# Start of the expert stage: ScalarE's shortening of the up-projection weights, and the split of weight cuts between GpSimd and VectorE

A Trainium2 kernel in raw Bass, reviewed for correctness before it was run.

## The reference

~~~python
import numpy as np
import jax
import jax.numpy as jnp
def _softmax(x, axis=-1):
    return jax.nn.softmax(x, axis=axis)
def _gelu(x):
    return jax.nn.gelu(x, approximate=True)
def _silu(x):
    return jax.nn.silu(x)
def _sigmoid(x):
    return jax.nn.sigmoid(x)
def _layernorm(x, axis=-1, eps=1e-05):
    m = jnp.mean(x, axis=axis, keepdims=True)
    v = jnp.var(x, axis=axis, keepdims=True)
    return (x - m) / jnp.sqrt(v + eps)
def _scatter_add(tgt, idx, src, axis=0):
    return tgt.at[idx].add(src)
def _segment_sum(src, seg, n):
    return jax.ops.segment_sum(src, seg, n)
kernel_name = 'mk_vit_tower_cls_d1_tok_img1024_r4_82cc04'
def setup_inputs(seed: int=0):
    np.random.seed(seed)
    _w = jnp.asarray
    def _rec_inputs():
        import jax
        import jax.numpy as jnp
        _rk = jax.random.key(seed)
        x = 7.22013e-05 + 1.00017 * jax.random.normal(jax.random.fold_in(_rk, 1), (8, 1, 512, 256), jnp.float32)
        cls_tok = 0.02 * jax.random.normal(jax.random.fold_in(_rk, 5), (1, 1, 256), jnp.float32)
        return (x, cls_tok)
    x, cls_tok = _rec_inputs()
    def _L0_tok_setup():
        import jax, jax.numpy as jnp
        import numpy as np
        import math
        EMBED_DIM = 256
        NUM_HEADS = 16
        HEAD_DIM = EMBED_DIM // NUM_HEADS
        INPUT_DIM = 256
        key = jax.random.key(seed)
        k_x, k_wqkv, k_wout = jax.random.split(key, 3)
        x = jax.random.normal(k_x, (4, 1, 512, INPUT_DIM), dtype=jnp.float32)
        def xavier(k, shape):
            fan_out, fan_in = shape
            bound = math.sqrt(6.0 / (fan_in + fan_out))
            return jax.random.uniform(k, shape, jnp.float32, -bound, bound)
        w_qkv = xavier(k_wqkv, (3 * EMBED_DIM, INPUT_DIM))
        b_qkv = jnp.zeros((3 * EMBED_DIM,), jnp.float32)
        w_out = xavier(k_wout, (EMBED_DIM, EMBED_DIM))
        b_out = jnp.zeros((EMBED_DIM,), jnp.float32)
        return {'x': x, 'w_qkv': w_qkv, 'b_qkv': b_qkv, 'w_out': w_out, 'b_out': b_out}
    _L0_tok_all = _L0_tok_setup()
    _L0_tok_in = {k: v for k, v in _L0_tok_all.items() if k in ('w_qkv', 'b_qkv', 'w_out', 'b_out')}
    del _L0_tok_all
    def _L0_attn_setup():
        import jax, jax.numpy as jnp
        import numpy as np
        BATCH, SEQ, D_MODEL, STATE_DIM = (8, 512, 256, 256)
        def _cayley_circulant_eigenvalues(a_params, n):
            half_n = n // 2
            a_full = jnp.zeros((n,), dtype=a_params.dtype)
            a_full = a_full.at[1:half_n].set(a_params[:half_n - 1])
            a_full = a_full.at[half_n + 1:].set(-a_params[:half_n - 1][::-1])
            omega = jnp.fft.fft(a_full).imag
            w2 = omega * omega
            denom = 1.0 + w2
            return ((1.0 - w2) / denom + 1j * (-2.0 * omega / denom)).astype(jnp.complex64)
        key = jax.random.key(seed)
        k1, k2, k3, k4 = jax.random.split(key, 4)
        u = jax.random.normal(k1, (BATCH, SEQ, D_MODEL), dtype=jnp.float32)
        a_params = jax.random.normal(k2, (STATE_DIM // 2,), dtype=jnp.float32) * 0.1
        B_w = jax.random.normal(k3, (STATE_DIM, D_MODEL), dtype=jnp.float32) / np.sqrt(D_MODEL).astype(np.float32)
        C_w = jax.random.normal(k4, (D_MODEL, STATE_DIM), dtype=jnp.float32) / np.sqrt(STATE_DIM).astype(np.float32)
        D = jnp.zeros((D_MODEL,), dtype=jnp.float32)
        return {'u': u, 'a_params': a_params, 'B_w': B_w, 'C_w': C_w, 'D': D}
    _L0_attn_all = _L0_attn_setup()
    _L0_attn_in = {k: v for k, v in _L0_attn_all.items() if k in ('a_params', 'B_w', 'C_w', 'D')}
    del _L0_attn_all
    def _L0_ffn_setup():
        import jax, jax.numpy as jnp
        import numpy as np
        B, S, H, I, E_ROUTED, TOP_K = (8, 512, 256, 512, 8, 2)
        def _expert(x, Wg, Wu, Wd):
            return jax.nn.silu(x @ Wg.T) * (x @ Wu.T) @ Wd.T
        key = jax.random.key(seed)
        ks = jax.random.split(key, 9)
        s = 0.02
        return {'x': jax.random.normal(ks[0], (B, S, H), dtype=jnp.float32), 'Wg_s': jax.random.normal(ks[1], (I, H), dtype=jnp.float32) * s, 'Wu_s': jax.random.normal(ks[2], (I, H), dtype=jnp.float32) * s, 'Wd_s': jax.random.normal(ks[3], (H, I), dtype=jnp.float32) * s, 'Wg': jax.random.normal(ks[4], (E_ROUTED, I, H), dtype=jnp.float32) * s, 'Wu': jax.random.normal(ks[5], (E_ROUTED, I, H), dtype=jnp.float32) * s, 'Wd': jax.random.normal(ks[6], (E_ROUTED, H, I), dtype=jnp.float32) * s, 'Wr': jax.random.normal(ks[7], (E_ROUTED, H), dtype=jnp.float32) * s, 'rb': jnp.zeros((E_ROUTED,), dtype=jnp.float32)}
    _L0_ffn_all = _L0_ffn_setup()
    _L0_ffn_in = {k: v for k, v in _L0_ffn_all.items() if k in ('Wg_s', 'Wu_s', 'Wd_s', 'Wg', 'Wu', 'Wd', 'Wr', 'rb')}
    del _L0_ffn_all
    return {'x': x, 'cls_tok': cls_tok, 'L0_tok_w_qkv': _L0_tok_in['w_qkv'], 'L0_tok_b_qkv': _L0_tok_in['b_qkv'], 'L0_tok_w_out': _L0_tok_in['w_out'], 'L0_tok_b_out': _L0_tok_in['b_out'], 'L0_attn_a_params': _L0_attn_in['a_params'], 'L0_attn_B_w': _L0_attn_in['B_w'], 'L0_attn_C_w': _L0_attn_in['C_w'], 'L0_attn_D': _L0_attn_in['D'], 'L0_ffn_Wg_s': _L0_ffn_in['Wg_s'], 'L0_ffn_Wu_s': _L0_ffn_in['Wu_s'], 'L0_ffn_Wd_s': _L0_ffn_in['Wd_s'], 'L0_ffn_Wg': _L0_ffn_in['Wg'], 'L0_ffn_Wu': _L0_ffn_in['Wu'], 'L0_ffn_Wd': _L0_ffn_in['Wd'], 'L0_ffn_Wr': _L0_ffn_in['Wr'], 'L0_ffn_rb': _L0_ffn_in['rb']}
def reference(x, cls_tok, L0_tok_w_qkv, L0_tok_b_qkv, L0_tok_w_out, L0_tok_b_out, L0_attn_a_params, L0_attn_B_w, L0_attn_C_w, L0_attn_D, L0_ffn_Wg_s, L0_ffn_Wu_s, L0_ffn_Wd_s, L0_ffn_Wg, L0_ffn_Wu, L0_ffn_Wd, L0_ffn_Wr, L0_ffn_rb):
    import jax
    import jax.numpy as jnp
    def _L0_tok_ref(x, w_qkv, b_qkv, w_out, b_out):
        import jax, jax.numpy as jnp
        import numpy as np
        import math
        EMBED_DIM = 256
        NUM_HEADS = 16
        HEAD_DIM = EMBED_DIM // NUM_HEADS
        INPUT_DIM = 256
        B, y, S, _ = x.shape
        qkv = jnp.einsum('bysd,ed->byse', x, w_qkv) + b_qkv
        qkv = qkv.reshape(B, S, NUM_HEADS, 3 * HEAD_DIM).transpose(0, 2, 1, 3)
        q, k, v = jnp.split(qkv, 3, axis=-1)
        logits = jnp.einsum('bhqd,bhkd->bhqk', q, k) / math.sqrt(HEAD_DIM)
        attn = jax.nn.softmax(logits, axis=-1)
        vals = jnp.einsum('bhqk,bhkd->bhqd', attn, v)
        vals = vals.transpose(0, 2, 1, 3).reshape(B, S, EMBED_DIM)
        return jnp.einsum('bse,oe->bso', vals, w_out) + b_out
    def _L0_attn_ref(u, a_params, B_w, C_w, D):
        import jax, jax.numpy as jnp
        import numpy as np
        BATCH, SEQ, D_MODEL, STATE_DIM = (8, 512, 256, 256)
        def _cayley_circulant_eigenvalues(a_params, n):
            half_n = n // 2
            a_full = jnp.zeros((n,), dtype=a_params.dtype)
            a_full = a_full.at[1:half_n].set(a_params[:half_n - 1])
            a_full = a_full.at[half_n + 1:].set(-a_params[:half_n - 1][::-1])
            omega = jnp.fft.fft(a_full).imag
            w2 = omega * omega
            denom = 1.0 + w2
            return ((1.0 - w2) / denom + 1j * (-2.0 * omega / denom)).astype(jnp.complex64)
        n = B_w.shape[0]
        lambdas = _cayley_circulant_eigenvalues(a_params, n)
        Bu = jnp.einsum('bsd,nd->bsn', u, B_w)
        def step(h, bu_t):
            Wh = jnp.fft.ifft(lambdas * jnp.fft.fft(h.astype(jnp.float32))).real.astype(h.dtype)
            h_new = Wh + bu_t
            return (h_new, h_new)
        h0 = jnp.zeros((u.shape[0], n), dtype=u.dtype)
        _, hs = jax.lax.scan(step, h0, jnp.swapaxes(Bu, 0, 1))
        y = jnp.einsum('sbn,dn->bsd', hs, C_w) + D * u
        return y
    def _L0_ffn_ref(x, Wg_s, Wu_s, Wd_s, Wg, Wu, Wd, Wr, rb):
        import jax, jax.numpy as jnp
        import numpy as np
        B, S, H, I, E_ROUTED, TOP_K = (8, 512, 256, 512, 8, 2)
        def _expert(x, Wg, Wu, Wd):
            return jax.nn.silu(x @ Wg.T) * (x @ Wu.T) @ Wd.T
        shared = _expert(x, Wg_s, Wu_s, Wd_s)
        logits = jnp.einsum('bsh,eh->bse', x, Wr) + rb
        probs = jax.nn.sigmoid(logits)
        scores, idx = jax.lax.top_k(probs, TOP_K)
        cw = (jax.nn.one_hot(idx, E_ROUTED, dtype=x.dtype) * scores[..., None]).sum(-2)
        out = shared
        for e in range(E_ROUTED):
            out = out + cw[..., e:e + 1] * _expert(x, Wg[e], Wu[e], Wd[e])
        return out
    h = _L0_tok_ref(x, L0_tok_w_qkv, L0_tok_b_qkv, L0_tok_w_out, L0_tok_b_out)
    h = jnp.concatenate([jnp.broadcast_to(cls_tok, (h.shape[0], 1, h.shape[2])), h], axis=1)
    h = h + _L0_attn_ref(_layernorm(h, axis=-1), L0_attn_a_params, L0_attn_B_w, L0_attn_C_w, L0_attn_D)
    h = h + _L0_ffn_ref(_layernorm(h, axis=-1), L0_ffn_Wg_s, L0_ffn_Wu_s, L0_ffn_Wd_s, L0_ffn_Wg, L0_ffn_Wu, L0_ffn_Wd, L0_ffn_Wr, L0_ffn_rb)
    return h
_drawn_inputs = setup_inputs
def setup_inputs(seed=0):
    import zlib
    import numpy as np
    out = dict(_drawn_inputs(seed))
    spreads = {'L0_tok_b_qkv': (0.0, 0.1),
     'L0_tok_b_out': (0.0, 0.1),
     'L0_attn_D': (0.0, 0.8),
     'L0_ffn_rb': (0.0, 0.8)}
    factors = {'L0_ffn_Wg_s': 8.0,
     'L0_ffn_Wu_s': 8.0,
     'L0_ffn_Wd_s': 8.0,
     'L0_ffn_Wg': 8.0,
     'L0_ffn_Wu': 8.0,
     'L0_ffn_Wd': 8.0,
     'L0_ffn_Wr': 8.0}
    for name, (base, spread) in spreads.items():
        noise = np.random.default_rng([zlib.crc32(name.encode()), seed]).standard_normal(out[name].shape)
        drawn = base * np.exp(spread * noise) if base else spread * noise
        out[name] = jnp.asarray(drawn.astype(out[name].dtype))
    for name, factor in factors.items():
        out[name] = (out[name] * factor).astype(out[name].dtype)
    return out
~~~

## The kernel before

This version passed the check below.

Parts that the change does not touch are left out, as marked.

~~~python
from contextlib import ExitStack
import numpy as np
import concourse.bass as bass
from concourse import mybir
FP32 = mybir.dt.float32
BF16 = mybir.dt.bfloat16
I32 = mybir.dt.int32
U32 = mybir.dt.uint32
ALU = mybir.AluOpType
ACT = mybir.ActivationFunctionType
AX = mybir.AxisListType
P = 128
B, S, D = 8, 512, 256
DC = D // P
TT = S // P
H, HD = 16, 16
G = 4
NG = H // G
PARTS = 3
Q_PART = (0, 0, 0, 1, 1, 2)
K_PART = (0, 1, 2, 0, 1, 0)
KROWS = HD * len(Q_PART)
SROWS = KROWS + PARTS
VW = 2 * HD
E = 8
F = 512
FC = F // P
T1 = S + 1
ROWS = B * T1
CAP = (ROWS + P - 1) // P
RING = 8
TILES = -(-((2 * ROWS + E * (P - 1)) // P) // RING) * RING
SPARE = TILES - 2 * ROWS // P
SLOTS = (E * CAP + SPARE) * P
EPS = 1e-5
# ... lines 36 to 41 left out
def places(nc, ctx):
    def sb(name, shape, dtype):
        return ctx.enter_context(nc.sbuf_tensor(name, shape, dtype))
    def pb(name, shape, dtype):
        return ctx.enter_context(nc.psum_tensor(name, shape, dtype))
    def sem(name):
        return ctx.enter_context(nc.semaphore(name))
# ... lines 49 to 236 left out
LOADS = 2 * len(Q_PART) + 1
# ... lines 238 to 263 left out
def stage_attention(nc, mem, dram):
    ident, identb = mem["ident"], mem["identb"]
    with ExitStack() as ctx:
# ... lines 267 to 300 left out
        LAST = B - 1
# ... lines 302 to 368 left out
        EARLY_PV = ((), (0, 1), (2,), (3, 4), (5,), (6, 7))
        LATE_PV = ((), (8, 9), (10, 11), (12,), (13, 14), (15,))
# ... lines 371 to 428 left out
                        score_by_query(b2, g2, j)
                    if j == 10 and prev:
                        turn_heads(bp, gp, next_max)
                    if 2 <= j < 8 and prev:
                        add_pv(bp, gp, LATE_PV[j - 2])
                    if j >= 10:
                        add_pv(b, g, EARLY_PV[j - 10])
            for g in range(2):
                pe.wait_ge(unit_in[g], 16 * LOADS)
                for k in range(G * TT):
                    score_by_query(0, g, k)
                    if g == 1 and k == 3:
                        turn_max(0, 0)
            for g in range(NG):
                unit(0, g)
            with pe.Fori(1, LAST) as b:
                for g in range(NG):
                    unit(b, g)
            for g in range(NG):
                unit(LAST, g)
            add_pv(LAST, NG - 1, range(8, 16))
            turn_heads(LAST, NG - 1, False)
        @block.vector
        def _(dve):
            def take_max(b, g, n):
                u = NG * b + g
                if n == 0 and not (isinstance(u, int) and u < 2):
                    dve.wait_ge(max_split, 4 * (u - 1))
                dve.wait_ge(query_scored, u * G * TT + 2 * n + 2)
                dve.tensor_reduce(neg_max[:, g % 2, 2 * n:2 * n + 2], by_query[:, 2 * (n % 2):2 * (n % 2) + 2, :], AX.X,
                                  ALU.max, negate=True).then_inc(max_taken, 1)
            def normalise(b, g):
                u = NG * b + g
                cols = turned[:, :].rearrange("p (t h w) -> p t h w", t=TT, h=G)
                dve.wait_ge(heads_turned, u + 1)
                dve.reciprocal(row_sum[:, :, :], cols[:, :, :, HD]).then_inc(sum_inv, 1)
                dve.wait_ge(sum_inv, u + 1)
                if g == 0:
                    dve.wait_ge(heads_stored, 16 * b)
                dve.tensor_tensor(heads[:, :, G * HD * g:G * HD * (g + 1)].rearrange("p t (h w) -> p t h w", h=G),
                                  cols[:, :, :, 0:HD],
                                  row_sum[:, :, :].unsqueeze(3).to_broadcast([P, TT, G, HD]),
                                  ALU.mult).then_inc(heads_done, 1)
            def unit(b, g):
                b2, g2 = b + (g + 2) // NG, (g + 2) % NG
                ahead = not (isinstance(b2, int) and b2 > LAST)
                prev = not (isinstance(b, int) and b == 0 and g == 0)
                for n in range(G * TT // 2):
                    if ahead:
                        take_max(b2, g2, n)
                    if n == 5 and prev:
                        normalise(*before(b, g))
            for g in range(2):
                for n in range(G * TT // 2):
                    take_max(0, g, n)
            for g in range(NG):
                unit(0, g)
            with dve.Fori(1, LAST) as b:
                for g in range(NG):
                    unit(b, g)
            for g in range(NG):
                unit(LAST, g)
            normalise(LAST, NG - 1)
        @block.scalar
        def _(act):
            def copy_max(b, g):
                u = NG * b + g
                act.wait_ge(max_turned, u + 1)
                if not (isinstance(u, int) and u < 1):
                    bp, gp = before(b, g)
                    act.wait_ge(max_in[gp], 16 * bp + 16)
                act.activation(max_rows[:, :], turned_max[0:PARTS * G * TT, :], ACT.Copy).then_inc(max_copied, 1)
            def exponentials(b, g, j):
                act.wait_ge(key_scored, G * TT * (NG * b + g) + j + 1)
                act.activation(probs[:, key_tile(j) // 2 * G + j // 2 % G, j % 2, :], by_key[:, j % 2, :], ACT.Exp,
                               scale=float(HD) ** -0.5).then_inc(exp_done[j % 2], 1)
            def copy_pv(b, g):
                act.wait_ge(unit_used[g], b + 1)
                act.wait_ge(heads_turned, NG * b + g)
                act.activation(heads_T[:, :], pv[:, :], ACT.Copy).then_inc(pv_copied, 1)
            def unit(b, g):
                b1, g1 = b + (g + 1) // NG, (g + 1) % NG
                for j in range(G * TT):
                    exponentials(b, g, j)
                    if j == 5 and not (isinstance(b1, int) and b1 > LAST):
                        copy_max(b1, g1)
                    if j == 8 and not (isinstance(b, int) and b == 0 and g == 0):
                        copy_pv(*before(b, g))
            copy_max(0, 0)
            for g in range(NG):
                unit(0, g)
            with act.Fori(1, LAST) as b:
                for g in range(NG):
                    unit(b, g)
            for g in range(NG):
                unit(LAST, g)
            copy_pv(LAST, NG - 1)
def top_two(dve, link, mem, probs, t):
    iota = mem["iota_e"][:, :].unsqueeze(1).to_broadcast([P, t, E])
    eq, key, least = mem["eq"][:, 0:t, :], mem["key"][:, 0:t, :], mem["least"][:, 0:t]
    for n in range(2):
        best, hot = mem["best"][:, 0:t, n], mem["hot"][:, 0:t, n, :]
        link(dve.tensor_reduce(best, probs, AX.X, ALU.max))
        link(dve.tensor_tensor(eq, probs, best.unsqueeze(2).to_broadcast([P, t, E]), ALU.is_equal))
        link(dve.tensor_scalar(eq, eq, -float(E), None, ALU.mult))
        link(dve.tensor_tensor(key, eq, iota, ALU.add))
        link(dve.tensor_reduce(least, key, AX.X, ALU.min))
        link(dve.tensor_tensor(hot, key, least.unsqueeze(2).to_broadcast([P, t, E]), ALU.is_equal))
        if n == 0:
            link(dve.tensor_scalar(key, hot, -4.0, None, ALU.mult))
            link(dve.tensor_tensor(probs, probs, key, ALU.add))
TOP_STEPS = 14
def slot_rows(dve, link, mem, t, row_id):
    pos, picked, slot_f = mem["pos"][:, 0:t, :], mem["eq"][:, 0:t, :], mem["slot_f"]
    for n in range(2):
        link(dve.tensor_tensor(picked, mem["hot"][:, 0:t, n, :], pos, ALU.mult))
        link(dve.tensor_reduce(slot_f[:, 0:t, n], picked, AX.X, ALU.add))
        link(dve.tensor_copy(mem["pay"][:, 0:t, n, 0], row_id))
        link(dve.tensor_copy(mem["pay"][:, 0:t, n, 1].bitcast(FP32), mem["best"][:, 0:t, n]))
SLOT_STEPS = 8
POOL_CUTS = ((0, 1, 2), (8, 11, 14))
DVE_CUTS = ((3, 4), (5, 6, 7, 9, 10, 12, 13, 15))
def shorten_weights(act, mem, n):
    w, part = (mem[("wg_" if n < E else "wu_") + name] for name in ("e", "short"))
    act.activation(short(part[:, n % E, :, :]), w[:, n % E, :, :], ACT.Copy).then_inc(mem["ev_cut"]["shortened"], 1)
def cut_weights(eng, mem, n):
    w, part, rest = (mem[("wg_" if n < E else "wu_") + name] for name in ("e", "short", "rest"))
    eng.wait_ge(mem["ev_cut"]["shortened"], n + 1)
    return eng.tensor_tensor(short(rest[:, n % E, :, :]), w[:, n % E, :, :], part[:, n % E, :, :], ALU.subtract)
def stage_mix(nc, mem, dram):
    ident = mem["ident"]
    with ExitStack() as ctx:
        sb, pb, sem = places(nc, ctx)
        heads = mem["heads_in"]
        h, u, ud = (mem["mix_" + n] for n in ("h", "u", "ud"))
        by_feature = "p (c t) n -> p c (t n)"
        heads_T, u_T, state, hidden = (mem["mix_" + n][:, :, :].rearrange(by_feature, c=DC)
                                       for n in ("heads_T", "u_T", "state", "hidden"))
        h2 = sb("mix_h2", [P, 2, TT, D], FP32)
        u2_T = sb("mix_u2_T", [P, DC, S], FP32)
        back = sb("mix_back", [P, 4, S], FP32)
        gate = sb("mix_gate", [P, FC, S], FP32)
        act_T = sb("mix_act_T", [P, FC, S], FP32)
        stats = sb("mix_stats", [P, TT, 6], FP32)
        mv = sb("mix_mv", [P, TT, 2], FP32)
        rstd = sb("mix_rstd", [P, TT], FP32)
        probs = sb("mix_probs", [P, TT, E], FP32)
        for name, shape in (("counts", [P, E]), ("need", [P, E]), ("ends", [P, E]), ("tile_f", [P, 2, TILES])):
            mem[name] = sb(name, shape, FP32)
        chosen = sb("mix_chosen", [P, TT + 1, E], BF16)
        cls_moments = sb("cls_moments", [P, 2, 6], FP32)
        cls_mv = sb("cls_mv", [P, 2, 2], FP32)
        cls_rstd = sb("cls_rstd", [P, 2], FP32)
        cls_probs = sb("cls_probs", [P, 1, E], FP32)
        cls_h = mem["cls_h"][:, :]
        cls_u, cls_ud, cls_u2 = (h2[:, 1, n, :] for n in range(3))
        cls_u_T, cls_state, cls_u2_T = gate[:, 0:2, P:2 * P], gate[:, 2:4, P:2 * P], gate[:, 0:2, 2 * P:3 * P]
        cls_gate, cls_act_T = gate[:, :, 0:P], act_T[:, :, 0:P]
        turn = pb("mix_turn", [P, DC, S], FP32)
        made = pb("mix_made", [P, 2, S], FP32)
        pairs = pb("mix_pairs", [P, 2, 2, S], FP32)
        cls_ps = [pairs[:, n // 2, n % 2, :] for n in range(4)]
        names = ("heads_in heads_turned hT_copied out_made h_done stats1 pow1 u_done ud_done u_turned uT_copied "
                 "bu_made state_done y_made h2_done stats2 pow2 u2_done u2_turned u2T_copied logits_made "
                 "logits_biased sigmoid chosen_done counts_made counts_read slots_ready slots_out "
                 "gate_made gate_done act_done down_made acc_done u2_stored "
                 "cls_stats cls_pow cls_u cls_turned cls_copied cls_bu cls_y cls_h2 cls_logits cls_biased cls_sigmoid "
                 "cls_up cls_silu cls_act cls_down cls_done cls_slots cls_stored "
                 "cls_steps tile_steps scatter_begun stats_ready ln_steps scan_steps top_steps slot_steps")
        ev = {n: sem("mix_" + n) for n in names.split()}
        ev["acc_stored"] = mem["acc_stored"]
        block = ctx.enter_context(nc.Block())
        cos, sin = mem["cos"][:, 1:T1], mem["sin"][:, 1:T1]
        out_rows = dram["out"]
        def batches(eng, step):
            step(0, 0, False, True, True)
            with eng.Fori(0, (B - 2) // 2) as i:
                for par in range(2):
                    step(2 * i + par + 1, 1 - par, True, True, True)
            step(B - 1, 1, True, True, False)
            step(B, 0, True, False, False)
        @block.sync
        def _(sp):
            def step(b, par, prev, this, nxt):
                if nxt:
                    sp.wait_ge(mem["heads_stored"], 16 * B)
                    sp.wait_ge(ev["heads_turned"], b + 1)
                    sp.dma_start(heads[:, :, :].rearrange("p t n -> p (t n)"),
                                 dram["heads"][bass.ds(b + 1, 1), :, :].rearrange("b p n -> p (b n)")
                                 ).then_inc(ev["heads_in"], 16)
                if not prev:
                    for name, rows, done in (("x_rows", cls_u2, "cls_h2"), ("out", cls_h, "cls_done")):
                        sp.wait_ge(ev[done], 2 if name == "x_rows" else 1)
                        sp.dma_start(dram[name][0:ROWS, :].rearrange("(b t) n -> b t n", t=T1)[:, 0, :],
                                     rows[0:B, :]).then_inc(ev["cls_stored"], 16)
                if this:
                    for name in ("wg_e", "wu_e", "wd_e"):
                        sp.dma_start(mem[name][:, bass.ds(b, 1), :, :], dram[name][:, bass.ds(b, 1), :, :]
                                     ).then_inc(mem["experts_in"], 16)
                    sp.wait_ge(ev["u2_done"], b + 1)
                    sp.dma_start(dram["x_rows"][bass.ds(T1 * b + 1, S), :].rearrange("(t p) n -> p t n", p=P),
                                 u[:, :, :]).then_inc(ev["u2_stored"], 16)
                if prev:
                    sp.wait_ge(ev["acc_done"], 2 * b)
                    sp.dma_start(out_rows[bass.ds(T1 * b - T1 + 1, S), :].rearrange("(t p) n -> p t n", p=P),
                                 h2[:, 1 - par, :, :]).then_inc(ev["acc_stored"], 16)
            batches(sp, step)
            sp.wait_ge(ev["u2_stored"], 16 * B)
        @block.gpsimd
        def _(pool):
            def inverse_deviation(b, which):
                pool.wait_ge(ev[f"stats{which}"], b + 1)
                pool.tensor_tensor(rstd[:, :], mv[:, :, 1], mem["minus_half"][:, 0:TT], ALU.pow).then_inc(ev[f"pow{which}"], 1)
            def step(b, par, prev, this, nxt):
                if this:
                    pool.wait_ge(ev["u_done"], b + 1)
                    pool.tensor_tensor(ud[:, :, :], u[:, :, :], mem["d_row"][:, :].unsqueeze(1).to_broadcast([P, TT, D]),
                                       ALU.mult).then_inc(ev["ud_done"], 1)
                    pool.wait_ge(ev["ud_done"], 2 * b + 1)
                    if prev:
                        pool.wait_ge(ev["acc_stored"], 16 * (b - 1))
                        pool.wait_ge(ev["cls_stored"], 32)
                    pool.tensor_tensor(h2[:, par, :, :], ud[:, :, :], h[:, :, :], ALU.add).then_inc(ev["ud_done"], 1)
                    inverse_deviation(b, 2)
                if not prev:
                    pool.wait_ge(ev["cls_slots"], 1)
                    for n in range(2):
                        pool.indirect_dma_start(
                            out=dram["table"], in_=mem["pay"][:, 0, n, :], in_offset=None,
                            out_offset=bass.IndirectOffsetOnAxis(ap=mem["slot_i"][:, 0, n:n + 1].bitcast(U32), axis=0)
                        ).then_inc(ev["slots_out"], 16)
                if prev:
                    pool.wait_ge(ev["slots_ready"], b)
                    pool.sem_inc(ev["scatter_begun"])
                    for t in range(TT):
                        for n in range(2):
                            pool.indirect_dma_start(
                                out=dram["table"], in_offset=None, in_=mem["pay"][:, t, n, :],
                                out_offset=bass.IndirectOffsetOnAxis(
                                    ap=mem["slot_i"][:, t, n:n + 1].bitcast(U32), axis=0)).then_inc(ev["slots_out"], 16)
                if nxt:
                    inverse_deviation(b + 1, 1)
                if not this:
                    for n in POOL_CUTS[0]:
                        cut_weights(pool, mem, n).then_inc(mem["ev_cut"]["pool"], 1)
                        pool.wait_ge(mem["ev_cut"]["pool"], n + 1)
# ... lines 675 to 870 left out
        def _(dve):
# ... lines 872 to 917 left out
            def step(b, par, prev, this, nxt):
                scan = chain(dve, ev["scan_steps"], 7 * b)
                if prev:
# ... lines 921 to 928 left out
                    if not this:
                        cut_weights(dve, mem, DVE_CUTS[0][0]).then_inc(mem["ev_cut"]["dve"], 1)
                if this:
                    dve.wait_ge(ev["bu_made"], b + 1)
# ... lines 933 to 950 left out
                if prev:
                    shared_act(b - 1, 2)
                    if not this:
                        cut_weights(dve, mem, DVE_CUTS[0][1]).then_inc(mem["ev_cut"]["dve"], 1)
                    shared_act(b - 1, 3)
                    if this:
# ... lines 957 to 1050 left out
def stage_experts(nc, mem, dram):
    ident = mem["ident"]
    R = RING
    X = 4
    with ExitStack() as ctx:
# ... lines 1056 to 1078 left out
        LOOPS = TILES // R
        @block.sync
        def _(sp):
            def load_slot(i, r):
                q = sp.value_load(tile_i[0:1, 0, bass.ds(R * i + r, 1)], min_val=0, max_val=SLOTS // P - 1)
                sp.dma_start(slot[:, r, :], dram["table"][bass.ds(q * P, P), :]).then_inc(slot_in[r], 16)
            for r in range(R):
                load_slot(0, r)
            with sp.Fori(0, LOOPS - 1) as i:
                for r in range(R):
                    sp.wait_ge(y_added, 16 * (R * i + r + 1))
                    load_slot(i + 1, r)
            sp.wait_ge(y_added, 16 * TILES)
        @block.gpsimd
        def _(pool):
            def gather(i, r):
                pool.wait_ge(slot_in[r % R], 16 * (i + r // R) + 16)
                if not (isinstance(i, int) and i == 0 and r < X):
                    pool.wait_ge(ev["x_turned"], R * i + r - X + 1)
                pool.sem_inc(ev["dma_begun"])
                pool.indirect_dma_start(
                    out=x_in[:, r % X, :], out_offset=None, in_=dram["x_rows"],
                    in_offset=bass.IndirectOffsetOnAxis(ap=slot[:, r % R, 0:1].bitcast(U32), axis=0)
                ).then_inc(x_gathered[r % X], 16)
            def add(i, r):
                pool.wait_ge(ev["y_done"], R * i + r + 1)
                pool.wait_ge(y_added, 16 * (R * i + r))
                pool.sem_inc(ev["dma_begun"])
                pool.indirect_dma_start(
                    out=dram["out"], in_=y[:, r % 2, :], in_offset=None, compute_op=ALU.add,
                    out_offset=bass.IndirectOffsetOnAxis(ap=slot[:, r, 0:1].bitcast(U32), axis=0)
                ).then_inc(y_added, 16)
            pool.wait_ge(mem["acc_stored"], 16 * B)
            for r in range(X):
                gather(0, r)
            for n in POOL_CUTS[1]:
                cut_weights(pool, mem, n).then_inc(mem["ev_cut"]["pool"], 1)
                pool.wait_ge(mem["ev_cut"]["pool"], len(POOL_CUTS[0]) + POOL_CUTS[1].index(n) + 1)
            with pool.Fori(0, LOOPS - 1) as i:
                for r in range(R):
                    add(i, r)
                    gather(i, r + X)
            for r in range(R):
                add(LOOPS - 1, r)
                if r < R - X:
                    gather(LOOPS - 1, r + X)
        @block.tensor
        def _(pe):
            def turn_x(i, r):
                t = R * i + r
                pe.wait_ge(x_gathered[r % X], 16 * (R // X * i + r // X) + 16)
                pe.wait_ge(ev["x_cut"], t)
                for c in range(DC):
                    mm = pe.transpose(ps_x[:, c * P:(c + 1) * P], x_in[:, r % X, c * P:(c + 1) * P], ident[:, :])
                mm.then_inc(ev["x_turned"], 1)
            def up(t, par, which, e):
                w = (wg_short, wg_rest) if which == 0 else (wu_short, wu_rest)
                if which == 0:
                    pe.wait_ge(ev["x_cut"], t + 1)
                    if not (isinstance(t, int) and t == 0):
                        pe.wait_ge(ev["acts_done"], t - 1)
                for c in range(DC):
                    mm = split_products(pe, ps_up[:, par, which, :], (x_T[:, par, c, :], x_rest[:, par, c, :]),
                                        [part[:, bass.ds(e, 1), c, :] for part in w], start=(c == 0), stop=(c == DC - 1))
                mm.then_inc(ev["gate_made" if which == 0 else "up_made"], 1)
            def turn_acts(t, par):
                pe.wait_ge(ev["acts_done"], t + 1)
                pe.wait_ge(ev["aT_copied"], t)
                for m in range(FC):
                    mm = pe.transpose(ps_a[:, m * P:(m + 1) * P], acts[:, par, m * P:(m + 1) * P], ident[:, :])
                mm.then_inc(ev["acts_turned"], 1)
            def down(i, r, e):
                pe.wait_ge(ev["aT_copied"], R * i + r + 1)
                pe.wait_ge(ev["y_done"], R * i + max(r - 1, 0))
                for m in range(FC):
                    mm = pe.matmul(ps_y[:, r % 2, 0:D], acts_T[:, m, :], mem["wd_e"][:, bass.ds(e, 1), m, :],
                                   start=(m == 0), stop=(m == FC - 1))
                mm.then_inc(ev["down_made"], 1)
            def expert(t):
                return pe.value_load(tile_i[0:1, 1, bass.ds(t, 1)], min_val=0, max_val=E - 1)
            pe.wait_ge(mem["experts_in"], 16 * 3 * E)
            for t in range(2):
                turn_x(0, t)
            pe.wait_ge(mem["ev_cut"]["dve"], sum(map(len, DVE_CUTS)))
            pe.wait_ge(mem["ev_cut"]["pool"], sum(map(len, POOL_CUTS)))
            first = expert(0)
            for which in range(2):
                up(0, 0, which, first)
            def body(i, last):
                for r in range(R):
                    t, par = R * i + r, r % 2
                    more = not (last and r == R - 1)
                    if more:
                        following = expert(t + 1)
                        up(t + 1, 1 - par, 0, following)
                    turn_acts(t, par)
                    if not (last and r >= R - 2):
                        turn_x(i, r + 2)
                    if more:
                        up(t + 1, 1 - par, 1, following)
                    down(i, r, expert(t))
            with pe.Fori(0, LOOPS - 1) as i:
                body(i, False)
            body(LOOPS - 1, True)
        @block.scalar
        def _(act):
            def silu(t, par):
                act.wait_ge(ev["gate_made"], t + 1)
                if not (isinstance(t, int) and t == 0):
                    act.wait_ge(ev["acts_done"], t - 1)
                act.activation(gate[:, par, :], ps_up[:, par, 0, :], ACT.Silu).then_inc(ev["silu"], 1)
            def body(i, last):
                for r in range(R):
                    t, par = R * i + r, r % 2
                    if not (last and r == R - 1):
                        silu(t + 1, 1 - par)
                    act.wait_ge(ev["acts_turned"], t + 1)
                    act.wait_ge(ev["down_made"], t)
                    act.activation(acts_T[:, :, :], ps_a[:, :].rearrange("p (m n) -> p m n", m=FC),
                                   ACT.Copy).then_inc(ev["aT_copied"], 1)
            act.wait_ge(mem["acc_stored"], 16 * B)
            for n in range(E, 2 * E):
                shorten_weights(act, mem, n)
            silu(0, 0)
            with act.Fori(0, LOOPS - 1) as i:
                body(i, False)
            body(LOOPS - 1, True)
        @block.vector
        def _(dve):
            def copy_x(t, par):
                dve.wait_ge(ev["x_turned"], t + 1)
                if not (isinstance(t, int) and t < 2):
                    dve.wait_ge(ev["up_made"], t - 1)
                turned = ps_x[:, 0:D].rearrange("p (c n) -> p c n", c=DC)
                dve.tensor_copy(short(x_T[:, par, :, :]), turned).then_inc(ev["xT_copied"], 1)
                dve.wait_ge(ev["xT_copied"], t + 1)
                dve.tensor_tensor(short(x_rest[:, par, :, :]), turned, x_T[:, par, :, :], ALU.subtract).then_inc(ev["x_cut"], 1)
            def act(t, par):
                dve.wait_ge(ev["silu"], t + 1)
                dve.wait_ge(ev["up_made"], t + 1)
                if not (isinstance(t, int) and t == 0):
                    dve.wait_ge(ev["acts_turned"], t - 1)
                dve.tensor_tensor(acts[:, par, :], gate[:, par, :], ps_up[:, par, 1, :], ALU.mult).then_inc(ev["acts_done"], 1)
            def weigh(i, r):
                dve.wait_ge(ev["down_made"], R * i + r + 1)
                if not (isinstance(i, int) and i == 0 and r < 2):
                    dve.wait_ge(y_added, 16 * (R * i + r - 1))
                dve.tensor_scalar(y[:, r % 2, :], ps_y[:, r % 2, 0:D], slot[:, r, 1:2].bitcast(FP32), None,
                                  ALU.mult).then_inc(ev["y_done"], 1)
            def body(i, last):
                for r in range(R):
                    t, par = R * i + r, r % 2
                    if not (last and r >= R - 2):
                        copy_x(t + 2, par)
                    if not (last and r == R - 1):
                        act(t + 1, 1 - par)
                    weigh(i, r)
            for n in DVE_CUTS[1]:
                cut_weights(dve, mem, n).then_inc(mem["ev_cut"]["dve"], 1)
            copy_x(0, 0)
            copy_x(1, 1)
            act(0, 0)
            body(0, False)
            with dve.Fori(1, LOOPS - 1) as i:
                body(i, False)
            body(LOOPS - 1, True)
INPUTS = ("x", "cls_tok", "L0_tok_w_qkv", "L0_tok_b_qkv", "L0_tok_w_out", "L0_tok_b_out", "L0_attn_a_params",
          "L0_attn_B_w", "L0_attn_C_w", "L0_attn_D", "L0_ffn_Wg_s", "L0_ffn_Wu_s", "L0_ffn_Wd_s", "L0_ffn_Wg",
          "L0_ffn_Wu", "L0_ffn_Wd", "L0_ffn_Wr", "L0_ffn_rb")
def laid_out(x, cls_tok, w_qkv, b_qkv, w_out, b_out, a_params, b_w, c_w, d, wg_s, wu_s, wd_s, wg, wu, wd, wr, rb):
    def chunks(w):
        return w.reshape(-1, P, w.shape[-1]).transpose(1, 0, 2)
    def experts(w):
        return w.transpose(0, 2, 1).reshape(E, -1, P, w.shape[1]).transpose(2, 0, 1, 3)
    w = w_qkv.reshape(H, 3, HD, D).transpose(3, 1, 0, 2).reshape(D, 3 * D)
    bias = b_qkv.reshape(H, 3, HD).transpose(1, 0, 2).reshape(3, D)
    return {
        "xT": x.reshape(B, S, D).transpose(0, 2, 1).reshape(B, DC, P, S), "cls": cls_tok.reshape(1, D),
        "wqkv": chunks(w), "bqk": bias[:2].reshape(4, P).T, "bv": bias[2:3], "wo_T": chunks(w_out.T),
        "bo": b_out.reshape(1, D), "a_params": a_params.reshape(P, 1), "b_w": chunks(b_w), "c_T": chunks(c_w.T),
        "d": d.reshape(1, D), "wg_s": chunks(wg_s.T), "wu_s": chunks(wu_s.T), "wd_s": chunks(wd_s.T),
        "wg_e": experts(wg), "wu_e": experts(wu), "wd_e": experts(wd), "wr_T": chunks(wr.T), "rb": rb.reshape(1, E),
    }
def constants():
    f32, n = np.float32, np.arange(D)
    k = np.arange(P)
    angle = 2 * np.pi / D * (np.outer(n, k) % D)
    nyquist = np.where(n % 2, -1.0, 1.0)
    to_planes = np.concatenate([np.cos(angle), -np.sin(angle)], 1)
    to_planes[:, P] = nyquist
    from_planes = 2.0 / D * to_planes
    from_planes[:, 0] /= 2
    from_planes[:, P] /= 2
    sine = -2 * np.sin(2 * np.pi / D * (np.outer(k + 1, k) % D))
    sine[P - 1] = 0
    rows = np.arange(SLOTS)
    p = np.arange(P)
    return {
        "ident": np.eye(P, dtype=f32),
        "before": (p[:, None] < p[None, :]).astype(f32),
        "sine": sine.astype(f32),
        "to_planes": to_planes.reshape(2, P, D).transpose(1, 0, 2).astype(f32),
        "from_planes": from_planes.reshape(2, P, D).transpose(1, 0, 2).astype(f32),
        "table_init": np.stack([ROWS + rows % P, 0 * rows], 1).astype(np.int32),
        "iota_e": np.tile(np.arange(E, dtype=f32), (P, 1)),
        "slot0": np.tile(np.arange(E, dtype=f32) * CAP * P, (P, 1)),
        "first": (p < B).astype(f32)[:, None],
        "spare": np.where(p[:, None] < B, p[:, None], SLOTS + p[:, None] + [[0, P]]).astype(f32),
        "cls_ids": np.where(p < B, T1 * p, 0).astype(f32)[:, None],
        "row_first": (1 + p[:, None] + P * np.arange(TT)[None, :]).astype(f32),
        "tile_index": np.tile(np.arange(TILES, dtype=f32), (P, 1)),
        "tile_rows": np.tile(np.arange(TILES, dtype=f32) * P, (P, 1)),
    }
def program(nc, dram):
    with ExitStack() as ctx:
        sb, _, sem = places(nc, ctx)
        mem = {"experts_in": sem("experts_in"), "heads_stored": sem("heads_stored"), "acc_stored": sem("acc_stored"),
               "ev_cut": {n: sem("weights_" + n) for n in ("shortened", "dve", "pool")}}
        def row(name):
            return dram[name].to_broadcast([P, dram[name].shape[1]])
        kept = {
            "ident": ([P, P], dram["ident"]), "bo_row": ([P, D], row("bo")), "d_row": ([P, D], row("d")),
            "wo_T": ([P, DC, D], dram["wo_T"]), "wr_T": ([P, DC, E], dram["wr_T"]), "rb_row": ([P, E], row("rb")),
            "wg_s": ([P, DC, F], dram["wg_s"]), "wu_s": ([P, DC, F], dram["wu_s"]), "wd_s": ([P, FC, D], dram["wd_s"]),
            "iota_e": ([P, E], dram["iota_e"]), "slot0": ([P, E], dram["slot0"]), "first": ([P, 1], dram["first"]),
            "spare": ([P, 2], dram["spare"]), "cls_ids": ([P, 1], dram["cls_ids"]),
            "cls_h": ([P, D], row("cls")), "row_id": ([P, TT], dram["row_first"]),
            "tile_index": ([P, TILES], dram["tile_index"]), "tile_rows": ([P, TILES], dram["tile_rows"]),
        }
        others = (
                ("identb", [P, P], BF16), ("before", [P, P], BF16), ("all_ones", [P, P], BF16), ("ones_e", [P, E], FP32),
                ("m1_T", [P, DC, D], FP32), ("m2_T", [P, 2, D], FP32), ("cos", [P, T1], FP32), ("sin", [P, T1], FP32),
                ("power", [P, 11, 2], FP32), ("state0", [P, 2], FP32), ("zeros", [P, D], FP32),
                ("minus_half", [P, TT], FP32),
                ("best", [P, TT, 2], FP32), ("hot", [P, TT, 2, E], FP32), ("eq", [P, TT, E], FP32), ("key", [P, TT, E], FP32),
                ("least", [P, TT], FP32), ("pos", [P, TT, E], FP32), ("slot_f", [P, TT, 2], FP32),
                ("slot_i", [P, TT, 2], I32), ("pay", [P, TT, 2, 2], I32), ("next_slot", [P, E], FP32),
                ("max_parts", [P, P // (G * TT), G * TT], BF16))
        for name, shape, dtype in (("ident", [P, P], FP32), ("wd_e", [P, E, FC, D], FP32), ("tile_i", [P, 2, TILES], I32)):
            mem[name] = sb("k_" + name, shape, dtype)
        with ExitStack() as later:
            for name in ("wg_rest", "wu_rest", "wg_short", "wu_short"):
                mem[name] = later.enter_context(nc.sbuf_tensor(name, [P, E, DC, F], FP32))
        until_cut = ctx.enter_context(ExitStack())
        for name in ("wg_e", "wu_e"):
            mem[name] = until_cut.enter_context(nc.sbuf_tensor("k_" + name, [P, E, DC, F], FP32))
# ... lines 1325 to 1352 left out
def kernel(**inputs):
# ... lines 1354 to 1358 left out
    dram = {name: nc.dram_tensor("in_" + name, a.shape, mybir.dt.from_np(a.dtype), kind="ExternalInput").ap()
            for name, a in arrays.items()}
    for name, shape, dtype in (
            ("qk", (B, 2, PARTS, D, S), BF16), ("v", (B, P, TT * H * VW), FP32), ("heads", (B, P, TT * D), FP32),
            ("x_rows", (ROWS + P, D), FP32), ("table", (SLOTS + 2 * P, 2), I32)):
        dram[name] = nc.dram_tensor("kept_" + name, shape, dtype, kind="Internal").ap()
    dram["out"] = nc.dram_tensor("out_rows", (ROWS + P, D), FP32, kind="ExternalOutput").ap()
# ... lines 1366 to 1369 left out
~~~

## The change

Each `wg` and `wu` expert weight is split into a short part and a remainder, so that their products can run as sums of short products. The change lets ScalarE shorten the eight `wu` experts as soon as the expert stage begins, so the work overlaps the last store of the mix stage. Cut 8, the first of the `wu` remainders, moves from GpSimd to VectorE. GpSimd must still wait for the output store and issue the first gathers before it cuts, so the move balances the two engines and lets the first expert tile start sooner.

~~~diff
--- before.py
+++ after.py
@@ -545,10 +545,10 @@
         link(dve.tensor_reduce(slot_f[:, 0:t, n], picked, AX.X, ALU.add))
         link(dve.tensor_copy(mem["pay"][:, 0:t, n, 0], row_id))
         link(dve.tensor_copy(mem["pay"][:, 0:t, n, 1].bitcast(FP32), mem["best"][:, 0:t, n]))
 SLOT_STEPS = 8
-POOL_CUTS = ((0, 1, 2), (8, 11, 14))
-DVE_CUTS = ((3, 4), (5, 6, 7, 9, 10, 12, 13, 15))
+POOL_CUTS = ((0, 1, 2), (11, 14))
+DVE_CUTS = ((3, 4), (5, 6, 7, 8, 9, 10, 12, 13, 15))
 def shorten_weights(act, mem, n):
     w, part = (mem[("wg_" if n < E else "wu_") + name] for name in ("e", "short"))
     act.activation(short(part[:, n % E, :, :]), w[:, n % E, :, :], ACT.Copy).then_inc(mem["ev_cut"]["shortened"], 1)
 def cut_weights(eng, mem, n):
@@ -1195,9 +1195,8 @@
                     act.wait_ge(ev["acts_turned"], t + 1)
                     act.wait_ge(ev["down_made"], t)
                     act.activation(acts_T[:, :, :], ps_a[:, :].rearrange("p (m n) -> p m n", m=FC),
                                    ACT.Copy).then_inc(ev["aT_copied"], 1)
-            act.wait_ge(mem["acc_stored"], 16 * B)
             for n in range(E, 2 * E):
                 shorten_weights(act, mem, n)
             silu(0, 0)
             with act.Fori(0, LOOPS - 1) as i:
~~~

## The check

The check is the build for the chip, then a run in the instruction-level simulator with its race detector on. The run must end, and the outputs must be finite and agree with the reference within bounds. The ways it can end:

A. it passes
B. a data race: two accesses to the same memory (SBUF, PSUM or DRAM) that nothing orders, a PSUM bank conflict among them
C. a semaphore race: a wait that different increments can meet, or an increment or clear that is not ordered with a wait and can change what the wait sees
D. deadlock or hang: instructions wait on each other for ever, whether the build finds the cycle, the simulator stops, or the run times out
E. NaN or inf turns up in an output or on the way
F. wrong values: finite, but they differ from the reference by more than the check allows
G. a read of memory that was never written or still holds another tile's data, or an access out of bounds
H. the build refuses the kernel: no space, an operand or instruction that the hardware rules do not allow, or a check of the builder such as low-precision accumulation
I. the chip stops the program with an error

## The review, before the run

**Reused SBUF under `wu_short` (highest risk).** `wg_rest, wu_rest, wg_short, wu_short` are allocated inside `with ExitStack() as later` and released at once. Each takes 8·2·512·4 = 32 KiB per partition. `wg_e` and `wu_e` then take the first two ranges, so each cut is made in place. The two `short` ranges lie over whatever is allocated next.

The mix stage writes `wg_short` in its last step, so that range must already be dead there. `heads_in` and the seven `mix_*` tensors are eight times 4 KiB, exactly 32 KiB, and fit it. `wu_short` then covers the following 32768 bytes.

`kept` without `ident` is about 18.2 KB and `others` about 11.3 KB, together 29.4 to 29.6 KB. The first tensor of `stage_mix` is `h2`, 8 KiB. By this count the last 3.1 to 3.3 KB of `wu_short`, inside expert 7 (n = 15), lie over `h2[:, 0]`. `h2[:, 1]` begins about 33.7 KB in, just past the end. The allocation lines are not shown, so this layout is inferred.

**Who still reads `h2`.** SP stores `h2[:, 1 - par, :, :]` to `out` and increments `acc_stored`. Step 7 (par 1) stores `h2[:, 0]` as the seventh store; step 8 (par 0) stores `h2[:, 1]` as the eighth.

The only wait on it shown in the mix stage is GpSimd's `pool.wait_ge(ev["acc_stored"], 16 * (b - 1))`, under `if this`. It reaches at most 16·6 = 96, at b = 7. SP ends with `sp.wait_ge(ev["u2_stored"], 16 * B)`, which covers different DMAs. Stores seven and eight therefore cross the stage boundary unwaited, and `acc_stored` lives in `mem` for that reason.

A barrier between engines at the end of the block does not complete SP's stores. The Trainium skill's page "DMA: Bandwidth & Descriptors" gives the completion semaphore as the ordering a kernel has.

**What orders ScalarE now.** Before the change, `act.wait_ge(mem["acc_stored"], 16 * B)` stood in front of the `wu` shortening. Now `shorten_weights` for n = 8..15 runs at once. GpSimd's `pool.wait_ge(mem["acc_stored"], 16 * B)` remains but does not order ScalarE, which next waits at `silu(0, 0)`, after all eight writes. The write of `wu_short[:, 7]` and the DMA read of `h2[:, 0]` appear to have no edge between them. The read probably finishes long before, so values may well come out right, but an ordering-based detector would report the pair.

**Other DMA readers in that range.** `cls_h` is covered by `pool.wait_ge(ev["cls_stored"], 32)`. `pay` and `slot_i` are read by the scatters. SP reads `table` at once in the expert stage, so those scatters must already be finished in the mix stage.

**Other expert buffers.** `x_in` follows GpSimd's wait. `x_T`, `gate`, `acts` and `y` follow the gathers through `x_turned`, `x_cut` and `gate_made`. These do not depend on the removed line.

**Cut counts.** GpSimd now makes 3 + 2 = 5 cuts, and its waits become 4 and 5. VectorE makes 2 + 9 = 11. PE waits on sums of the tuple lengths, so it follows. All sixteen indices appear once. Safe.

**Order of `shortened`.** ScalarE alone increments it, in order 0..15, and cut n waits for n + 1. VectorE's cut 8 needs 9. Safe.

**Deadlock.** The shortening waits on nothing in this stage. GpSimd gathers before it cuts, and VectorE cuts before `copy_x`. PE's second `turn_x` waits for the first `x_cut`, which depends on neither PE wait on the cuts. No cycle.

**Load of `wu_e`.** The mix stage already shortens `wg_e` of every expert, so it presumably waits on `experts_in`. Those loads then do not depend on the removed wait.

**Numerics, PSUM, space.** Same operations on a different engine for one expert; no PSUM or allocation change.

**Least trust:** the unguarded `shorten_weights` loop against the `h2` stores. It is harmless only if the hidden layout keeps `h2` clear of `wu_short`.

A 27%, B 65%, C 1%, D 1%, E 1%, F 2%, G 2%, H 0.5%, I 0.5%

Forecast: B.

## The result

The version failed with a data race.

~~~text
RaceCondition: Single-core race (core 0)
WRITE(wu_short) without proper synchronization with prior op READ(mix_h2) that updates acc_stored to 112, but this WRITE only waited on acc_stored >= 96. The prior op is SDMA packets on HWDGE queue of SP (qSPDynamicHW) engines 0,1,2,3,4,5,6,7,8,9,10,11,12,13,14,15 (#543 on engine 0).
Prior Instruction I-3554 :  SP DMACopy wait:S[mix_acc_done]>=14 out=[dt.float32@out_rows_set+788224:[[256, 128], [32768, 4], [1, 256]]] in=[dt.float32@mix_h2_set:[[2048, 128], [256, 4], [1, 256]]] queue=qSPDynamicHW mode=Copy oob_is_err=True cce_op=AluOpType.bypass single_packet=False ant_dge_precooked=True  update:S[acc_stored]+=16
Current Instruction I-7562 : ACT Activation out=[dt.float32r@wu_short_set+7168:[[8192, 128], [1, 1024]]] in=[dt.float32@k_wu_e_set+7168:[[8192, 128], [1, 1024]], 0, 1, 0] func=ActivationFunctionType.Copy  update:S[weights_shortened]++1
~~~

## The repair

A later version passed the same check. Against the failing version:

~~~diff
--- before.py
+++ after.py
@@ -1191,18 +1191,20 @@
                 for r in range(R):
                     t, par = R * i + r, r % 2
                     if not (last and r == R - 1):
                         silu(t + 1, 1 - par)
                     act.wait_ge(ev["acts_turned"], t + 1)
                     act.wait_ge(ev["down_made"], t)
                     act.activation(acts_T[:, :, :], ps_a[:, :].rearrange("p (m n) -> p m n", m=FC),
                                    ACT.Copy).then_inc(ev["aT_copied"], 1)
             for n in range(E, 2 * E):
+                if n == 2 * E - 1:
+                    act.wait_ge(mem["acc_stored"], 16 * B)
                 shorten_weights(act, mem, n)
             silu(0, 0)
             with act.Fori(0, LOOPS - 1) as i:
                 body(i, False)
             body(LOOPS - 1, True)
         @block.vector
         def _(dve):
             def copy_x(t, par):
                 dve.wait_ge(ev["x_turned"], t + 1)
~~~

## Why

**The two accesses.** The tool names a DMA read of `mix_h2` and a ScalarE write of `wu_short`, and reports them as touching the same memory. `wu_short` is entered on the inner stack `with ExitStack() as later`, so its range is released again and later tensors may lie there. `mix_h2` is allocated in `stage_mix`, and the report shows that at least part of it lies under `wu_short`.

**Which store.** The prior instruction waits for `S[mix_acc_done]>=14`. SP's line is `sp.wait_ge(ev["acc_done"], 2 * b)`, so b = 7. The destination confirms it: the first row is T1·7 − T1 + 1 = 513·6 + 1 = 3079, and 3079·256 = 788224, the printed offset. In that step par is 1, so the source `h2[:, 1 - par, :, :]` is plane 0, which agrees with a source pattern that starts at offset 0. It is the seventh store, and 7·16 = 112 is the value in the message.

**Which write.** The output offset is 7168 = 7·1024, with 1024 elements per expert (DC·F = 2·512). That is expert 7 of `wu_short`, hence n = 15, the last trip of `for n in range(E, 2 * E):`.

**Why only 96.** The wait shown in the mix stage is GpSimd's `pool.wait_ge(ev["acc_stored"], 16 * (b - 1))`, inside `if this`. Its largest value is at b = 7: 16·6 = 96, or six stores. SP's closing wait, `sp.wait_ge(ev["u2_stored"], 16 * B)`, concerns other DMAs. ScalarE enters the expert stage with a count of 96, six stores' worth; the lines that pass the 96 on to it are not shown.

The deleted line `act.wait_ge(mem["acc_stored"], 16 * B)` stood in front of the shortening and raised this to 128. GpSimd keeps the same wait, but ScalarE next waits in `silu(0, 0)`, after all eight writes.

**The repair.** It puts the wait back inside the loop, under `if n == 2 * E - 1:`, just before the write that was reported. ScalarE cannot start that write until all eight stores have counted. This is a real order between the DMA's reads and the write, so it cures the race. Later ScalarE work comes after the wait in program order.

The value 128 is also the careful choice. Stores seven and eight count on one semaphore, and SP does not wait for one before it issues the other. The Trainium skill's page "DMA: Bandwidth & Descriptors" says that early increments of a later DMA can fill the count of an earlier one, so a wait for 112 would not prove that store seven was done. A wait for 112 was not run.

**What has no part in it.** `POOL_CUTS` and `DVE_CUTS` stay as changed in the version that passed, so moving cut 8 to VectorE is not the fault. Shortening n = 8..14 before the wait passes the check too.

**Not settled.** The number of overlapping bytes is not printed. Neither is whether `h2[:, 1]`, the source of the eighth store, also meets `wu_short`. The report names one pair and does not show whether others would have followed.

## On a chip

The hazard is real on a chip: the Trainium skill's page "DMA: Bandwidth & Descriptors" makes the completion semaphore the ordering a kernel has, so a late seventh store could read weight bits in place of `h2` and write them into batch 6's rows of `out`. Whether it would happen is not shown, since the code puts seven other shortenings before the reported write and no run shows wrong values.

## The review in hindsight

The forecast was right, and the tool's message bears out its main steps. The deciding one was to count the waits rather than trust the stage boundary: "It reaches at most 16·6 = 96, at b = 7", and then "Stores seven and eight therefore cross the stage boundary unwaited". The message has the same 96 and, for the seventh store, 112.

The second step was to work out the released range under `wu_short` by adding up allocation sizes. The review placed the overlap "inside expert 7 (n = 15)" against `h2[:, 0]`, and the reported write is that expert and the reported read is that plane. It marked the layout as inferred, as it had to, because the allocation lines are left out.

It also checked that GpSimd's remaining wait "does not order ScalarE", which a reader who sees the same wait on another engine may take for cover. Its figures of 3.1 to 3.3 KB of overlap, and of `h2[:, 1]` lying clear, are neither confirmed nor refuted. No real flaw shows.

## What to carry to other kernels

When a change deletes or moves a semaphore wait, list every later access of that engine, and of engines ordered through it, up to a wait that restores the lost order, and check what else lives in those bytes, tensors of the previous stage included. Count the highest value that any remaining wait reaches: here the wait shown in the mix stage stops at the count of six of eight stores, and a wait on GpSimd did not protect a write on ScalarE. If only one write of a loop meets the old reader, a wait just before that write keeps the overlap for the writes before it. Where several DMAs in flight share a semaphore, wait for the full count of all of them.
